# A change to a kernel

A Trainium2 kernel in raw Bass. Each change is traced through the code before it is run; then its result is given, and at the end why.

## The inputs

From the reference program:

~~~python
kernel_name = 'mk_lm_tower_d2_tok_ids256_r4_20ade0'
~~~

The reference program's inputs, by name, type and shape:

~~~text
x: int32 [2, 2048]
L0_tok_ple_table: float32 [32000, 512]
L0_attn_ln1_g: float32 [64]
L0_attn_ln1_b: float32 [64]
L0_attn_qkv_w: float32 [64, 192]
L0_attn_qkv_b: float32 [192]
L0_attn_bias_table: float32 [1023]
L0_attn_scale: float32 []
L0_attn_proj_w: float32 [64, 64]
L0_attn_proj_b: float32 [64]
L0_attn_ln2_g: float32 [64]
L0_attn_ln2_b: float32 [64]
L0_ffn_gate_w: float32 [64, 8]
L0_ffn_gate_b: float32 [8]
L0_ffn_w1: float32 [8, 64, 256]
L0_ffn_b1: float32 [8, 256]
L0_ffn_w2: float32 [8, 256, 64]
L0_ffn_b2: float32 [8, 64]
L1_attn_Wq: float32 [64, 64]
L1_attn_Wk: float32 [64, 64]
L1_attn_Wv: float32 [64, 64]
L1_attn_Wo: float32 [64, 64]
L1_ffn_Wq_pk: float32 [64, 512]
L1_ffn_pk_keys: float32 [2, 64, 8, 32]
L1_ffn_Wq: float32 [64, 512]
L1_ffn_keys_table: float32 [32768, 64]
L1_ffn_values_table: float32 [32768, 64]
L1_ffn_Wo: float32 [512, 64]
~~~

## The kernel

This version passes the check below. Parts that the changes do not touch are left out, as marked.

~~~python
from contextlib import ExitStack
import concourse.bass as bass
from concourse import mybir
ALU = mybir.AluOpType
ACT = mybir.ActivationFunctionType
AX = mybir.AxisListType
F32 = mybir.dt.float32
BF16 = mybir.dt.bfloat16
I32 = mybir.dt.int32
U32 = mybir.dt.uint32
U16 = mybir.dt.uint16
P = 128
D = 64
B, N = 2, 2048
TILES = B * N // P
BT = N // P
CH = 512
# ... lines 18 to 21 left out
E, F = 8, 256
CAP = 5 * B * N // (4 * E)
HEADS, NK, TOPK = 8, 64, 16
REACH = N - P
WIDE = REACH + N
# ... lines 27 to 32 left out
def bcast(ap, axis, shape):
    return ap.unsqueeze(axis).to_broadcast(shape)
class Link:
    def __init__(self, eng, sem):
        self.eng, self.sem, self.n = eng, sem, 0
    def __call__(self, ins):
        self.mark(ins)
        self.wait()
    def mark(self, ins):
        self.n += 1
        ins.then_inc(self.sem, 1)
    def wait(self):
        self.eng.wait_ge(self.sem, self.n)
    def restart(self):
        self.eng.wait_ge(self.sem, self.n)
        self.eng.sem_clear(self.sem)
        self.n = 0
def hold(eng, started, sem, value):
    value = eng.to_reg(value)
    eng.wait_ge(started, 1)
    eng.wait_ge(sem, value)
def layer_norm(nc, dve, link, src, dst, sq, st, s_var, s_std, n, affine=None):
    full = [P, TILES, D]
# ... lines 56 to 60 left out
    nc.vector.tensor_scalar(st[:, 1, :], st[:, 1, :], 1.0 / D, EPS, ALU.mult, ALU.add).then_inc(s_var, 1)
# ... lines 62 to 66 left out
        link(nc.vector.tensor_tensor(dst, dst, bcast(gain, 1, full), ALU.mult))
        link(nc.vector.tensor_tensor(dst, dst, bcast(shift, 1, full), ALU.add))
def root(nc, act, st, s_var, s_std, n):
    act.wait_ge(s_var, n)
    nc.scalar.activation(st[:, 2, :], st[:, 1, :], ACT.Sqrt).then_inc(s_std, 1)
def build(nc, A, out):
    with ExitStack() as whole:
        def sb(name, shape, dt=F32, ctx=whole):
            return ctx.enter_context(nc.sbuf_tensor(name, shape, dt))
        def ps(name, shape, dt=F32, ctx=whole):
            return ctx.enter_context(nc.psum_tensor(name, shape, dt))
        def sem(name, ctx=whole):
            return ctx.enter_context(nc.semaphore(name))
        h = sb("h", [P, TILES, D])
        xn = sb("xn", [P, TILES, D])
        xT = sb("xT", [P, TILES * P])
        st = sb("st", [P, 4, TILES])
        ident = sb("ident", [P, P])
        ident16 = sb("ident16", [P, P], BF16)
# ... lines 86 to 91 stand in the diff
                for g in range(TILES // 4):
                    if g >= 2:
                        pe.wait_ge(s_cp, g - 1)
                    for k in range(4):
                        last = nc.tensor.transpose(tp[g % 2][0:D, k * P:(k + 1) * P], xn[:, 4 * g + k, :], ident[:, :])
                    last.then_inc(s_tr, 1)
            def on_act():
                for g in range(TILES // 4):
                    act.wait_ge(s_tr, g + 1)
                    nc.scalar.activation(xT[0:D, g * CH:(g + 1) * CH], tp[g % 2][0:D, :], ACT.Copy).then_inc(s_cp, 1)
            return on_pe if phase == "pe" else on_act
        with ExitStack() as c:
            ids = sb("ids", [P, TILES], I32, c)
            idf = sb("idf", [P, TILES], F32, c)
# ... lines 106 to 117 stand in the diff
                dve.wait_ge(s_ids, 16)
                link(nc.vector.tensor_copy(idf[:, :], ids[:, :]))
                link(nc.vector.tensor_scalar(wrap[:, :], idf[:, :], 0.0, float(VOCAB), ALU.is_lt, ALU.mult))
                link(nc.vector.tensor_tensor(idf[:, :], idf[:, :], wrap[:, :], ALU.add))
                link(nc.vector.tensor_scalar(idf[:, :], idf[:, :], 0.0, float(VOCAB - 1), ALU.max, ALU.min))
# ... lines 123 to 129 stand in the diff
            def _(pool):
                nc.gpsimd.iota(rci[:, :], [[P, BT]], base=0, channel_multiplier=1).then_inc(s_iota, 1)
                nc.gpsimd.memset(ident[:, :], 0.0).then_inc(s_fill, 1)
                nc.gpsimd.memset(ident16[:, :], 0.0).then_inc(s_fill, 1)
                nc.gpsimd.memset(causal[:, :], 0.0).then_inc(s_fill, 1)
                pool.wait_ge(s_fill, 3)
                nc.gpsimd.affine_select(out=ident[:, :], in_=ident[:, :], compare_op=ALU.not_equal, fill=1.0,
                                        base=0, pattern=[[-1, P]], channel_multiplier=1)
                nc.gpsimd.affine_select(out=ident16[:, :], in_=ident16[:, :], compare_op=ALU.not_equal, fill=1.0,
                                        base=0, pattern=[[-1, P]], channel_multiplier=1)
                nc.gpsimd.affine_select(out=causal[:, :], in_=causal[:, :], compare_op=ALU.is_ge, fill=FAR,
                                        base=REACH, pattern=[[-1, WIDE]], channel_multiplier=1).then_inc(s_started, 1)
                pool.wait_ge(s_rows, 1)
                for t in range(TILES):
                    pool.indirect_dma_start(h[:, t, :], None, A["ple"],
                                            bass.IndirectOffsetOnAxis(ap=rows[:, t:t + 1], axis=0)).then_inc(s_tok, 16)
                pool.wait_ge(s_tok, 16 * TILES)
        def biased_attention(c, load, w0, wp, qkb, v_bias, proj_bias, table, scale, dest):
# ... lines 148 to 163 left out
            with ExitStack() as cc:
                s_w, s_qk, s_qkc, s_v, s_vc, s_pad = (sem("a0" + n, cc) for n in ("s_w", "s_qk", "s_qkc", "s_v", "s_vc", "s_pad"))
# ... lines 166 to 168 left out
                def _(sp):
                    for dst, src in load:
                        sp.dma_start(dst, src).then_inc(s_w, 16)
                    sp.wait_ge(s_w, 16 * nload)
                @block.tensor
                def _(pe):
                    pe.wait_ge(s_w, 16 * nload)
                    pe.wait_ge(s_pad, 1)
                    for g in range(TILES * P // CH):
                        if g >= 2:
                            pe.wait_ge(s_qkc, 2 * (g - 1))
                        nc.tensor.matmul(tp[g % 2][:, :], w0[:, 0:2 * D], xT[:, g * CH:(g + 1) * CH],
                                         start=True, stop=True).then_inc(s_qk, 1)
                    for g in range(TILES // 8):
                        for k in range(8):
                            last = nc.tensor.matmul(S[:, g * CH + k * D:g * CH + (k + 1) * D],
                                                    xT[:, (8 * g + k) * P:(8 * g + k + 1) * P], w0[:, 2 * D:3 * D],
                                                    start=True, stop=True)
                        last.then_inc(s_v, 1)
                @block.scalar
                def _(act):
                    for g in range(TILES * P // CH):
                        act.wait_ge(s_qk, g + 1)
                        for k, dst in ((0, qT), (1, kT)):
                            nc.scalar.activation(dst[0:D, g * CH:(g + 1) * CH], tp[g % 2][k * D:(k + 1) * D, :],
                                                 ACT.Identity, bias=qkb[:, k:k + 1]).then_inc(s_qkc, 1)
                @block.vector
                def _(dve):
                    nc.vector.memset(w0[D:P, :], 0.0).then_inc(s_pad, 1)
                    for pad in (kT, qs[0], qs[1]):
                        nc.vector.memset(pad[D:P, :], 0.0)
                    for g in range(TILES // 8):
                        dve.wait_ge(s_v, g + 1)
                        nc.vector.tensor_tensor(v[:, 8 * g:8 * g + 8, :], S[:, g * CH:(g + 1) * CH].rearrange("p (k d) -> p k d", d=D),
                                                bcast(v_bias, 1, [P, 8, D]), ALU.add).then_inc(s_vc, 1)
            names = "s_qs s_scores s_read s_max s_prob s_tp s_tpc s_o s_ob s_obt s_obs s_proj s_link s_done"
            (s_qs, s_scores, s_read, s_max, s_prob, s_tp, s_tpc, s_o, s_ob, s_obt, s_obs, s_proj, s_link,
             s_done) = (sem("a0" + n, c) for n in names.split())
# ... lines 207 to 223 left out
            def _(act):
                nc.scalar.preload_act_table(ACT.Exp)
                def stage(j, k):
                    nc.scalar.activation(qs[k][0:D, :], qT[:, bass.ds((2 * j + k) * P, P)], ACT.Copy).then_inc(s_qs, 1)
# ... lines 228 to 231 left out
                def turn_over(i):
                    act.wait_ge(s_obt, i + 1)
                    nc.scalar.activation(obT[:, :], OT, ACT.Copy).then_inc(s_obs, 1)
                def item(j, k, first, more):
# ... lines 236 to 240 left out
                    for q in range(NCH):
                        act.wait_ge(s_tp, NCH * i + q + 1)
                        nc.scalar.activation(probT[:, q * CH:(q + 1) * CH], tp[q % 2][:, :], ACT.Copy).then_inc(s_tpc, 1)
# ... lines 244 to 251 left out
            def _(pe):
# ... lines 253 to 260 left out
                def turn_over(i):
                    hold(pe, s_started, s_ob, i + 1)
                    nc.tensor.transpose(OT, ob[:, :], ident[:, :]).then_inc(s_obt, 1)
# ... lines 264 to 295 left out
            def _(dve):
# ... lines 297 to 323 left out
        def relu_attention(c, w3):
            TG = CH // P
            GROUPS = BT // TG
# ... lines 327 to 344 left out
            def _(sp):
                sp.dma_start(w3[0:D, :, :], A["L1_attn_wT"]).then_inc(s_w, 16)
            @block.gpsimd
            def _(pool):
                nc.gpsimd.memset(tri[:, :], 1.0).then_inc(s_fill, 1)
                pool.wait_ge(s_fill, 1)
                nc.gpsimd.affine_select(out=tri[:, :], in_=tri[:, :], compare_op=ALU.is_ge, fill=0.0,
                                        base=0, pattern=[[1, P]], channel_multiplier=-1).then_inc(s_tri, 1)
            @block.tensor
            def _(pe):
                def scores(b, g):
                    for m in range(TG * (g + 1)):
                        first = max(m - TG * g, 0) * P
# ... lines 358 to 396 left out
                with pe.Fori(0, B) as b:
                    for g in range(NCH):
                        nc.tensor.matmul(S[:, g * CH:(g + 1) * CH], w3[:, 0:2, :].rearrange("c a d -> c (a d)"),
                                         xT[:, bass.ds(b * N + g * CH, CH)], start=True, stop=True).then_inc(s_qk, 1)
# ... lines 401 to 415 left out
            def _(act):
                nc.scalar.preload_act_table(ACT.Relu)
                def turned(b, g):
                    act.wait_ge(s_obt, b * GROUPS + g + 1)
                    nc.scalar.activation(obT[:, :], OT[0:D, :], ACT.Copy).then_inc(s_obs, 1)
                with act.Fori(0, B) as b:
                    for g in range(NCH):
                        act.wait_ge(s_qk, b * NCH + g + 1)
                        for k, to in enumerate((qT, kT)):
                            nc.scalar.activation(to[0:D, g * CH:(g + 1) * CH], S[k * D:(k + 1) * D, g * CH:(g + 1) * CH],
                                                 ACT.Copy).then_inc(s_qkc, 1)
                    for g in range(GROUPS):
                        for m in range(TG * g):
                            act.wait_ge(s_scores, b * BLOCKS + below(g) + TG * g + m + 1)
                            nc.scalar.activation(probT[g % 2][:, m, :], S[:, m % NCH * CH:(m % NCH + 1) * CH],
                                                 ACT.Relu).then_inc(s_relu, 1)
# ... lines 432 to 436 left out
            def _(dve):
                nc.vector.memset(w3[D:P, :, :], 0.0).then_inc(s_pad, 1)
# ... lines 439 to 445 left out
                def divided(b, g):
                    dve.wait_ge(s_o, b * GROUPS + g + 1)
                    nc.vector.tensor_tensor(ob[:, :, :], O[:, 0:TG * D].rearrange("p (u d) -> p u d", d=D),
                                            bcast(rc[:, TG * g:TG * (g + 1)], 2, [P, TG, D]), ALU.mult).then_inc(s_ob, 1)
                def residual(b, g):
                    dve.wait_ge(s_proj, b * GROUPS + g + 1)
                    at = h[:, bass.ds(b * BT + TG * g, TG), :]
                    nc.vector.tensor_tensor(at, PR[:, 0:TG * D].rearrange("p (u d) -> p u d", d=D), at,
                                            ALU.add).then_inc(s_res, 1)
# ... lines 455 to 473 left out
        def norm_block(name, c, src, affines, dst=None, add_to=None, load=(), transpose=True):
            sq = sb(name + "sq", [P, TILES, D], F32, c)
            tp = [ps(f"{name}tp{k}", [P, CH], F32, c) for k in range(2)]
            s_w, s_var, s_std, s_norm, s_tr, s_cp, s_link = (sem(name + n, c) for n in (
                "s_w", "s_var", "s_std", "s_norm", "s_tr", "s_cp", "s_link"))
            block = c.enter_context(nc.Block())
            if load:
                @block.sync
                def _(sp):
                    for to, frm in load:
                        sp.dma_start(to, frm).then_inc(s_w, 16)
            @block.vector
            def _(dve):
                link = Link(dve, s_link)
                if load:
                    dve.wait_ge(s_w, 16 * len(load))
                at = src
                for n, affine in enumerate(affines):
                    layer_norm(nc, dve, link, at, xn[:, :, :], sq[:, :, :], st, s_var, s_std, n + 1, affine)
                    at = xn[:, :, :]
                if add_to is not None:
                    link(nc.vector.tensor_tensor(add_to, add_to, xn[:, :, :], ALU.add))
                nc.vector.memset(sq[:, 0, 0:1], 0.0).then_inc(s_norm, 1)
            @block.scalar
            def _(act):
                for n in range(len(affines)):
                    root(nc, act, st, s_var, s_std, n + 1)
                if transpose:
                    transposed("act", None, act, tp, s_norm, s_tr, s_cp)()
            if transpose:
                @block.tensor
                def _(pe):
                    transposed("pe", pe, None, tp, s_norm, s_tr, s_cp)()
        with ExitStack() as l0:
# ... lines 508 to 516 left out
            with ExitStack() as c:
                line = sb("line", [P, LX], F32, c)
                s_line, s_long, s_out, s_back, s_fill = (sem(n, c) for n in (
# ... lines 520 to 523 left out
                def _(sp):
                    sp.dma_start(line[:, 0:known], A["L0_attn_bias_table"].partition_broadcast(P)).then_inc(s_line, 16)
                    sp.wait_ge(s_long, 1)
                    sp.dma_start(shear.rearrange("(p n) -> p n", n=LX), line[:, :]).then_inc(s_out, 16)
                    sp.wait_ge(s_out, 16)
                    sp.dma_start(table[:, 0:1024], shear[0:P * (LX - 1)].rearrange("(p n) -> p n", n=LX - 1)[:, P - 1:P - 1 + 1024]
                                 ).then_inc(s_back, 16)
                @block.vector
                def _(dve):
                    dve.wait_ge(s_line, 16)
                    nc.vector.tensor_copy(line[:, known:LX], line[:, known - 1:known].to_broadcast([P, LX - known])).then_inc(s_long, 1)
                    dve.wait_ge(s_back, 16)
                    nc.vector.tensor_copy(table[:, 1024:WIDE], table[:, 1023:1024].to_broadcast([P, WIDE - 1024])).then_inc(s_fill, 1)
# ... lines 537 to 548 left out
            with ExitStack() as c:
                norm_block("n1", c, ao[:, :, :], [(vecs[:, 4, :], vecs[:, 5, :])], add_to=h[:, :, :], transpose=False)
        with ExitStack() as c:
            norm_block("n2", c, h[:, :, :], [None])
        with ExitStack() as moe:
            gw = sb("gw", [P, E], F32, moe)
            gb = sb("gb", [P, E], F32, moe)
            w1 = sb("w1", [P, E * F], F32, moe)
            w2 = sb("w2", [P, E, 2, D], F32, moe)
            b1 = sb("b1", [P, 2 * E], F32, moe)
            b2 = sb("b2", [P, E * D], F32, moe)
            rank = sb("rank", [P, E], F32, moe)
            ranki = sb("ranki", [P, E], I32, moe)
            upto = sb("upto", [P, P], F32, moe)
            ones = sb("ones", [P, P], F32, moe)
            lg = sb("lg", [P, TILES, E], F32, moe)
            pr = sb("pr", [P, TILES, E], F32, moe)
            one = sb("one", [P, TILES, E], F32, moe)
            run = [sb(f"run{k}", [P, TILES, E], F32, moe) for k in range(2)]
# ... lines 568 to 573 stand in the diff
                pc = ps("pc", [P, 2, TILES * E], F32, c)
                s_w, s_lg, s_sub, s_exp, s_one, s_cum, s_link, s_tri, s_rank, s_pad = (sem("m" + n, c) for n in (
                    "s_w", "s_lg", "s_sub", "s_exp", "s_one", "s_cum", "s_link", "s_tri", "s_rank", "s_pad"))
                block = c.enter_context(nc.Block())
                loads = [(gw[0:D, :], A["L0_ffn_gate_w"]), (gb[:, :], A["L0_ffn_gate_b"].partition_broadcast(P)),
                         (w1[0:D, :].rearrange("d (e f) -> d e f", e=E), A["L0_ffn_w1"].rearrange("e d f -> d e f")),
                         (w2[:, :, :, :].rearrange("p e a d -> p (e a) d"),
                          A["L0_ffn_w2"].rearrange("e (a p) d -> p (e a) d", p=P)),
                         (b1[:, :], A["b1_cols"]), (b2[:, :], A["L0_ffn_b2"].rearrange("e d -> (e d)").partition_broadcast(P))]
                @block.sync
                def _(sp):
                    for to, frm in loads:
                        sp.dma_start(to, frm).then_inc(s_w, 16)
# ... lines 587 to 593 stand in the diff
                    nc.gpsimd.affine_select(out=upto[:, :], in_=upto[:, :], compare_op=ALU.is_ge, fill=0.0,
                                            base=0, pattern=[[1, P]], channel_multiplier=-1).then_inc(s_tri, 1)
                @block.tensor
                def _(pe):
                    pe.wait_ge(s_w, 16 * len(loads))
                    pe.wait_ge(s_pad, 1)
                    for t in range(TILES):
                        last = nc.tensor.matmul(pl[:, t * E:(t + 1) * E], xT[:, t * P:(t + 1) * P], gw[:, :],
                                                start=True, stop=True)
                    last.then_inc(s_lg, 1)
                    pe.wait_ge(s_tri, 3)
                    pe.wait_ge(s_one, 1)
                    flat = one[:, :, :].rearrange("p t e -> p (t e)")
                    nc.tensor.matmul(pc[:, 0, :], upto[:, :], flat, start=True, stop=True)
                    nc.tensor.matmul(pc[:, 1, :], ones[:, :], flat, start=True, stop=True).then_inc(s_cum, 1)
                @block.scalar
                def _(act):
                    act.wait_ge(s_sub, 1)
                    nc.scalar.activation(pr[:, :, :], lg[:, :, :], ACT.Exp).then_inc(s_exp, 1)
                @block.vector
                def _(dve):
                    link = Link(dve, s_link)
# ... lines 616 to 621 stand in the diff
                    link(nc.vector.tensor_tensor(lg[:, :, :], pl[:, :].rearrange("p (t e) -> p t e", e=E),
                                                 bcast(gb[:, :], 1, full), ALU.add))
                    link(nc.vector.tensor_reduce(t0[:, :], lg[:, :, :], AX.X, ALU.max))
                    nc.vector.tensor_tensor(lg[:, :, :], lg[:, :, :], bcast(t0[:, :], 2, full), ALU.subtract).then_inc(s_sub, 1)
                    dve.wait_ge(s_exp, 1)
                    link(nc.vector.tensor_reduce(t1[:, :], pr[:, :, :], AX.X, ALU.add))
                    link(nc.vector.reciprocal(t1[:, :], t1[:, :]))
                    link(nc.vector.tensor_tensor(pr[:, :, :], pr[:, :, :], bcast(t1[:, :], 2, full), ALU.mult))
                    link(nc.vector.tensor_reduce(t0[:, :], pr[:, :, :], AX.X, ALU.max))
                    link(nc.vector.tensor_tensor(lg[:, :, :], pr[:, :, :], bcast(t0[:, :], 2, full), ALU.is_equal))
                    link(nc.vector.tensor_tensor(lg[:, :, :], lg[:, :, :], bcast(rank[:, :], 1, full), ALU.mult))
                    link(nc.vector.tensor_reduce(t1[:, :], lg[:, :, :], AX.X, ALU.max))
                    nc.vector.tensor_tensor(one[:, :, :], lg[:, :, :], bcast(t1[:, :], 2, full), ALU.is_equal).then_inc(s_one, 1)
                    dve.wait_ge(s_cum, 1)
                    link(nc.vector.tensor_copy(run[0][:, :, :], pc[:, 1, :].rearrange("p (t e) -> p t e", e=E)))
                    at, step = 0, 1
                    while step < TILES:
                        nc.vector.tensor_copy(run[1 - at][:, 0:step, :], run[at][:, 0:step, :])
                        link(nc.vector.tensor_tensor(run[1 - at][:, step:, :], run[at][:, step:, :],
                                                     run[at][:, 0:TILES - step, :], ALU.add))
                        at, step = 1 - at, 2 * step
                    link(nc.vector.tensor_tensor(gate[:, :, :], run[at][:, :, :],
# ... lines 644 to 724 stand in the diff
            w3 = sb("w3", [P, 4, D], F32, c)
            relu_attention(c, w3)
        with ExitStack() as c:
            norm_block("n4", c, h[:, :, :], [None])
        with ExitStack() as c:
            memory(nc, A, out, c, sb, ps, sem, h, xT, ident, ident16, causal, s_started)
def memory(nc, A, out, c, sb, ps, sem, h, xT, ident, ident16, causal, s_started):
    W = 2 * D
    RING = 4
    CREDIT = RING
    keys = sb("keys", [P, HEADS // 2, N], F32, c)
    vals = sb("vals", [P, BT, HEADS, D], F32, c)
    rowbuf = [sb(f"rowbuf{r}", [P, TOPK, W], F32, c) for r in range(RING)]
    prob = [sb(f"prob{k}", [P, N], F32, c) for k in range(2)]
    probT = sb("probT", [P, N], F32, c)
    wq = sb("wq", [D, HEADS * D], F32, c)
    wo = sb("wo", [P, 4, D], F32, c)
    msim = sb("msim", [D, HEADS * 2 * NK], F32, c)
# ... lines 743 to 775 left out
    with ExitStack() as cc:
# ... lines 777 to 779 left out
        s_w, s_m, s_mc, s_zero, s_iota = (sem("p" + n, cc) for n in ("s_w", "s_m", "s_mc", "s_zero", "s_iota"))
        block = cc.enter_context(nc.Block())
# ... lines 782 to 784 left out
        def _(sp):
            for to, frm in loads:
                sp.dma_start(to, frm).then_inc(s_w, 16)
        @block.tensor
        def _(pe):
            pe.wait_ge(s_w, 16 * len(loads))
            for m in range(HEADS * 2):
                last = nc.tensor.matmul(pm[:, m * NK:(m + 1) * NK], wd[:, m, :], kd[:, m, :], start=True, stop=True)
            last.then_inc(s_m, 1)
        @block.scalar
        def _(act):
            act.wait_ge(s_m, 1)
            for k in range(2):
                nc.scalar.activation(msim[:, k * CH:(k + 1) * CH], pm[:, k * CH:(k + 1) * CH], ACT.Copy).then_inc(s_mc, 1)
        @block.gpsimd
        def _(pool):
            nc.gpsimd.iota(headi[:, :, :], [[NK * NK, HEADS], [0, TOPK]], base=0, channel_multiplier=0).then_inc(s_iota, 1)
            nc.gpsimd.iota(placei[:, :], [[1, NC]], base=0, channel_multiplier=0).then_inc(s_iota, 1)
            nc.gpsimd.memset(vals[:, :, :, :], 0.0).then_inc(s_zero, 1)
        @block.vector
        def _(dve):
            dve.wait_ge(s_iota, 2)
            nc.vector.tensor_copy(headrow[:, :, :], headi[:, :, :])
            nc.vector.tensor_copy(place[:, :], placei[:, :])
            for few, at, n in FEW:
                nc.vector.tensor_copy(placefew[:, few:few + n], placei[:, at:at + n])
            nc.vector.memset(keys[:, :, :], 0.0)
            for k in range(2):
                nc.vector.memset(qs[k][(1 - k) * D:(2 - k) * D, :], 0.0)
# ... lines 814 to 818 left out
    s_xs, s_xsim, s_sim, s_top, s_q, s_qs, s_acc, s_kt, s_key, s_scores, s_max, s_prob, s_tp, s_tpc, s_o, s_rinv, s_ob = (
        sem("q" + n, c) for n in "s_xs s_xsim s_sim s_top s_q s_qs s_acc s_kt s_key s_scores s_max s_prob s_tp s_tpc s_o s_rinv s_ob".split())
    s_obt, s_obtc, s_pr, s_res, s_out, s_diff, s_wexp, s_row, s_scaled, s_link = (
        sem("q" + n, c) for n in "s_obt s_obtc s_pr s_res s_out s_diff s_wexp s_row s_scaled s_link".split())
    s_rows = [sem(f"s_rows{r}", c) for r in range(RING)]
# ... lines 824 to 829 left out
    block = c.enter_context(nc.Block())
# ... lines 831 to 839 left out
    def _(pool):
        def tile(j, k, first, more):
            t = 2 * j + k
            for hd in range(HEADS):
                if hd % HH == 0:
                    hold(pool, s_started, s_row, 2 * t + hd // HH + 1)
                hold(pool, s_started, s_acc, t * HEADS + hd + 1 - RING + CREDIT)
                for m in range(TOPK):
                    pool.indirect_dma_start(rowbuf[hd % RING][:, m, :], None, A["memory"],
                                            bass.IndirectOffsetOnAxis(ap=row[k][:, hd, m:m + 1], axis=0)
                                            ).then_inc(s_rows[hd % RING], 16)
        turns(pool, tile)
    @block.sync
    def _(sp):
        def tile(j, k, first, more):
            t = 2 * j + k
            sp.wait_ge(s_res, t + 1)
            sp.dma_start(out[bass.ds(t, 1), :, :].rearrange("a p d -> p (a d)"),
                         h[:, bass.ds(t, 1), :].rearrange("p a d -> p (a d)")).then_inc(s_out, 16)
        turns(sp, tile)
        sp.wait_ge(s_out, 16 * TILES)
    @block.scalar
    def _(act):
        nc.scalar.preload_act_table(ACT.Exp)
        def stage(t, k):
            nc.scalar.activation(xs[k][:, :], xT[0:D, bass.ds(t * P, P)], ACT.Copy).then_inc(s_xs, 1)
        def stage_ahead(t):
            nc.scalar.activation(xsim[:, :], xT[0:D, bass.ds(t * P, P)], ACT.Copy).then_inc(s_xsim, 1)
# ... lines 868 to 870 left out
        def scale_rows(t, k, hd):
            act.wait_ge(s_rows[hd % RING], 16 * TOPK * (t * (HEADS // RING) + hd // RING + 1))
# ... lines 873 to 880 left out
        def attend(n, hd):
            for q in range(NCH):
                act.wait_ge(s_tp, NCH * n + q + 1)
                nc.scalar.activation(probT[:, q * CH:(q + 1) * CH], tp[q % 2][:, :], ACT.Copy).then_inc(s_tpc, 1)
            act.wait_ge(s_rinv, n + 1)
            act.wait_ge(s_o, n + 1)
            nc.scalar.activation(ob[:, hd * D:(hd + 1) * D], O, ACT.Copy, scale=rinv[:, :]).then_inc(s_ob, 1)
        def output(t):
            act.wait_ge(s_obt, t + 1)
            nc.scalar.activation(obT[:, :], tp[0][:, :], ACT.Copy).then_inc(s_obtc, 1)
# ... lines 891 to 928 left out
    def _(pe):
# ... lines 930 to 996 left out
    def _(dve):
        link = Link(dve, s_link)
# ... lines 999 to 1018 left out
        def candidates():
# ... lines 1020 to 1022 left out
            at = 0
# ... lines 1024 to 1099 left out
        def output(t):
            dve.wait_ge(s_pr, t + 1)
            at = h[:, bass.ds(t, 1), :].rearrange("p a d -> p (a d)")
# ... lines 1103 to 1158 left out
~~~

## The check

Each version is built for the chip and then run in the instruction-level simulator with its race detector on. The run must end, and the outputs must be finite and agree with the reference within bounds. A version can fail by a data race, a semaphore race, a deadlock, NaN or inf, wrong values, a read of memory that it has not written, or a refusal by the build. The simulator fills memory that was never written with NaN and refuses most reads of bytes that still belong to an earlier tile.

## Change 1, to the kernel above

~~~diff
--- before.py
+++ after.py
@@ -86,6 +86,8 @@
         causal = sb("causal", [P, WIDE], BF16)
         rc = sb("rc", [P, BT])
         s_started = sem("s_started")
+        slots_in = nc.dram_tensor("slots_in", (E * CAP + B * N, D), F32, kind="Internal").ap()
+        slots_out = nc.dram_tensor("slots_out", (E * CAP, D), F32, kind="Internal").ap()
         def transposed(phase, pe, act, tp, s_norm, s_tr, s_cp):
             def on_pe():
                 pe.wait_ge(s_norm, 1)
@@ -106,12 +108,18 @@
             wrap = sb("wrap", [P, TILES], F32, c)
             rows = sb("rows", [P, TILES], U32, c)
             rci = sb("rci", [P, BT], I32, c)
-            s_ids, s_rows, s_link, s_tok, s_iota, s_fill = (sem(n, c) for n in (
-                "s_ids", "s_rows", "s_link0", "s_tok", "s_iota", "s_fill"))
+            s_ids, s_rows, s_link, s_tok, s_iota, s_fill, s_zero, s_clear = (sem(n, c) for n in (
+                "s_ids", "s_rows", "s_link0", "s_tok", "s_iota", "s_fill", "s_zero", "s_clear"))
             block = c.enter_context(nc.Block())
             @block.sync
             def _(sp):
                 sp.dma_start(ids[:, :], A["ids"]).then_inc(s_ids, 16)
+                sp.wait_ge(s_zero, 1)
+                part = E * CAP // 2
+                for k in range(2):
+                    sp.dma_start(slots_in[k * part:(k + 1) * part, :].rearrange("(p n) d -> p (n d)", p=P - D),
+                                 xT[D:P, 0:part * D // (P - D)]).then_inc(s_clear, 16)
+                sp.wait_ge(s_clear, 32)
             @block.vector
             def _(dve):
                 link = Link(dve, s_link)
@@ -123,7 +131,7 @@
                 nc.vector.tensor_scalar(rows[:, :], idf[:, :], float(PLE // D), float(PLE_START // D),
                                         ALU.mult, ALU.add).then_inc(s_rows, 1)
                 dve.wait_ge(s_iota, 1)
-                nc.vector.memset(xT[D:P, :], 0.0)
+                nc.vector.memset(xT[D:P, :], 0.0).then_inc(s_zero, 1)
                 link(nc.vector.tensor_scalar(rc[:, :], rci[:, :], 1.0, None, ALU.max))
                 link(nc.vector.reciprocal(rc[:, :], rc[:, :]))
             @block.gpsimd
@@ -568,6 +576,15 @@
             gate = sb("gate", [P, TILES, E], F32, moe)
             t0 = sb("t0", [P, TILES], F32, moe)
             t1 = sb("t1", [P, TILES], F32, moe)
+            keep = sb("keep", [P, TILES], F32, moe)
+            slot = sb("slot", [P, TILES], F32, moe)
+            put = sb("put", [P, TILES], U32, moe)
+            take = sb("take", [P, TILES], U32, moe)
+            weight = sb("weight", [P, TILES], F32, moe)
+            firsti = sb("firsti", [P, E], I32, moe)
+            first = sb("first", [P, E], F32, moe)
+            sparei = sb("sparei", [P, TILES], I32, moe)
+            spare = sb("spare", [P, TILES], F32, moe)
             full = [P, TILES, E]
             with ExitStack() as c:
                 pl = ps("pl", [P, TILES * E], F32, c)
@@ -587,7 +604,9 @@
                     sp.wait_ge(s_w, 16 * len(loads))
                 @block.gpsimd
                 def _(pool):
-                    nc.gpsimd.iota(ranki[:, :], [[-1, E]], base=E, channel_multiplier=0).then_inc(s_rank, 1)
+                    nc.gpsimd.iota(ranki[:, :], [[-1, E]], base=E, channel_multiplier=0)
+                    nc.gpsimd.iota(firsti[:, :], [[CAP, E]], base=-1, channel_multiplier=0)
+                    nc.gpsimd.iota(sparei[:, :], [[P, TILES]], base=E * CAP, channel_multiplier=1).then_inc(s_rank, 1)
                     nc.gpsimd.memset(upto[:, :], 1.0).then_inc(s_tri, 1)
                     nc.gpsimd.memset(ones[:, :], 1.0).then_inc(s_tri, 1)
                     pool.wait_ge(s_tri, 2)
@@ -616,6 +635,8 @@
                     nc.vector.memset(gw[D:P, :], 0.0).then_inc(s_pad, 1)
                     nc.vector.memset(w1[D:P, :], 0.0)
                     dve.wait_ge(s_rank, 1)
+                    nc.vector.tensor_copy(first[:, :], firsti[:, :])
+                    nc.vector.tensor_copy(spare[:, :], sparei[:, :])
                     link(nc.vector.tensor_copy(rank[:, :], ranki[:, :]))
                     dve.wait_ge(s_lg, 1)
                     dve.wait_ge(s_w, 16 * len(loads))
@@ -644,81 +665,128 @@
                                                  pc[:, 1, :].rearrange("p (t e) -> p t e", e=E), ALU.subtract))
                     link(nc.vector.tensor_tensor(gate[:, :, :], gate[:, :, :],
                                                  pc[:, 0, :].rearrange("p (t e) -> p t e", e=E), ALU.add))
-                    link(nc.vector.tensor_scalar(gate[:, :, :], gate[:, :, :], float(CAP), None, ALU.is_le))
                     link(nc.vector.tensor_tensor(gate[:, :, :], gate[:, :, :], one[:, :, :], ALU.mult))
-                    link(nc.vector.tensor_tensor(gate[:, :, :], gate[:, :, :], bcast(t0[:, :], 2, full), ALU.mult))
+                    link.mark(nc.vector.tensor_reduce(t1[:, :], gate[:, :, :], AX.X, ALU.add))
+                    link(nc.vector.tensor_tensor(lg[:, :, :], one[:, :, :], bcast(first[:, :], 1, full), ALU.mult))
+                    link.mark(nc.vector.tensor_scalar(keep[:, :], t1[:, :], float(CAP), None, ALU.is_le))
+                    link(nc.vector.tensor_reduce(slot[:, :], lg[:, :, :], AX.X, ALU.add))
+                    link.mark(nc.vector.tensor_tensor(weight[:, :], keep[:, :], t0[:, :], ALU.mult))
+                    link(nc.vector.tensor_tensor(slot[:, :], slot[:, :], t1[:, :], ALU.add))
+                    link(nc.vector.tensor_scalar(slot[:, :], slot[:, :], 0.0, float(E * CAP - 1), ALU.max, ALU.min))
+                    link.mark(nc.vector.tensor_tensor(take[:, :], slot[:, :], keep[:, :], ALU.mult))
+                    link(nc.vector.tensor_tensor(slot[:, :], slot[:, :], spare[:, :], ALU.subtract))
+                    link(nc.vector.tensor_tensor(slot[:, :], slot[:, :], keep[:, :], ALU.mult))
+                    link(nc.vector.tensor_tensor(put[:, :], slot[:, :], spare[:, :], ALU.add))
             with ExitStack() as c:
-                mid = [[sb(f"mid{k}{a}", [P, CH], F32, c) for a in range(2)] for k in range(2)]
+                RUN = CAP // P
+                REST = CAP - CH
+                xe = sb("xe", [P, E, RUN, D], F32, c)
+                xeT = sb("xeT", [P, E * CAP], F32, c)
+                mid = [sb(f"mid{k}", [P, 2, CAP], F32, c) for k in range(2)]
+                ye = sb("ye", [P, E, RUN, D], F32, c)
                 y = sb("y", [P, TILES, D], F32, c)
-                ye = [sb(f"ye{k}", [P, E, D], F32, c) for k in range(4)]
-                fine = sb("fine", [P, TILES * D], F32, c)
-                fini = sb("fini", [P, TILES * D], I32, c)
-                ph = [[ps(f"ph{k}{a}", [P, CH], F32, c) for a in range(2)] for k in range(2)]
-                py = ps("py", [P, 4, E * D], F32, c)
-                s_h, s_relu, s_y, s_taken, s_link, s_sum = (sem("x" + n, c) for n in (
-                    "s_h", "s_relu", "s_y", "s_taken", "s_link", "s_sum"))
+                CHUNK = 8
+                fine = sb("fine", [P, CHUNK * D], F32, c)
+                fini = sb("fini", [P, CHUNK * D], I32, c)
+                ph = [ps(f"ph{k}", [P, 3, CH], F32, c) for k in range(2)]
+                py = [ps(f"py{k}", [P, CH], F32, c) for k in range(2)]
+                s_pad, s_put, s_xe, s_turned, s_turnc, s_h, s_relu, s_y, s_ye, s_back, s_link = (
+                    sem("x" + n, c) for n in "s_pad s_put s_xe s_turned s_turnc s_h s_relu s_y s_ye s_back s_link".split())
+                s_take = [sem(f"xs_take{n}", c) for n in range(TILES // CHUNK)]
                 block = c.enter_context(nc.Block())
-                GROUPS = TILES // 4
+                def part(k, a):
+                    return ph[k][:, a, :], ph[k][:, 2, a * REST:(a + 1) * REST]
+                @block.gpsimd
+                def _(pool):
+                    for t in range(TILES):
+                        pool.indirect_dma_start(slots_in, bass.IndirectOffsetOnAxis(ap=put[:, t:t + 1], axis=0),
+                                                xn[:, t, :], None).then_inc(s_put, 16)
+                    pool.wait_ge(s_back, 16 * E)
+                    for t in range(TILES):
+                        pool.indirect_dma_start(y[:, t, :], None, slots_out,
+                                                bass.IndirectOffsetOnAxis(ap=take[:, t:t + 1], axis=0)).then_inc(s_take[t // CHUNK], 16)
+                @block.sync
+                def _(sp):
+                    sp.wait_ge(s_put, 16 * TILES)
+                    for e in range(E):
+                        sp.dma_start(xe[:, e, :, :].rearrange("p k d -> p (k d)"),
+                                     slots_in[e * CAP:(e + 1) * CAP, :].rearrange("(p k) d -> p (k d)", p=P)).then_inc(s_xe, 16)
+                        sp.wait_ge(s_xe, 16 * (e + 1))
+                    for e in range(E):
+                        sp.wait_ge(s_ye, e + 1)
+                        sp.dma_start(slots_out[e * CAP:(e + 1) * CAP, :].rearrange("(p k) d -> p (k d)", p=P),
+                                     ye[:, e, :, :].rearrange("p k d -> p (k d)")).then_inc(s_back, 16)
+                    sp.wait_ge(s_back, 16 * E)
                 @block.tensor
                 def _(pe):
-                    with pe.Fori(0, GROUPS) as g:
-                        def widen(e):
+                    def turn(g):
+                        pe.wait_ge(s_xe, 16 * ((4 * g + 3) // RUN + 1))
+                        if g >= 2:
+                            pe.wait_ge(s_turnc, g - 1)
+                        for i in range(4 * g, 4 * g + 4):
+                            last = nc.tensor.transpose(py[g % 2][0:D, i % 4 * P:(i % 4 + 1) * P], xe[:, i // RUN, i % RUN, :],
+                                                       ident[:, :])
+                        last.then_inc(s_turned, 1)
+                    def widen(e):
+                        for a in range(2):
+                            for to, at, n in zip(part(e % 2, a), (0, CH), (CH, REST)):
+                                last = nc.tensor.matmul(to, w1[:, e * F + a * P:e * F + (a + 1) * P],
+                                                        xeT[:, e * CAP + at:e * CAP + at + n], start=True, stop=True)
+                        last.then_inc(s_h, 1)
+                    def narrow(e):
+                        pe.wait_ge(s_relu, e + 1)
+                        if e >= 2:
+                            pe.wait_ge(s_ye, e - 1)
+                        for k in range(RUN):
                             for a in range(2):
-                                last = nc.tensor.matmul(ph[e % 2][a][:, :], w1[:, e * F + a * P:e * F + (a + 1) * P],
-                                                        xT[:, bass.ds(g * CH, CH)], start=True, stop=True)
-                            last.then_inc(s_h, 1)
-                        def narrow(e):
-                            pe.wait_ge(s_relu, g * E + e + 1)
-                            if e == 0:
-                                pe.wait_ge(s_taken, 4 * g + 4)
-                            for t in range(4):
-                                for a in range(2):
-                                    last = nc.tensor.matmul(py[:, t, e * D:(e + 1) * D], mid[e % 2][a][:, t * P:(t + 1) * P],
-                                                            w2[:, e, a, :], start=(a == 0), stop=(a == 1))
-                            if e == E - 1:
-                                last.then_inc(s_y, 1)
-                        widen(0)
-                        for e in range(E):
-                            if e + 1 < E:
-                                widen(e + 1)
-                            narrow(e)
+                                last = nc.tensor.matmul(py[e % 2][:, k * D:(k + 1) * D], mid[e % 2][:, a, k * P:(k + 1) * P],
+                                                        w2[:, e, a, :], start=(a == 0), stop=(a == 1))
+                        last.then_inc(s_y, 1)
+                    for g in range(E * RUN // 4):
+                        turn(g)
+                    pe.wait_ge(s_turnc, E * RUN // 4)
+                    pe.wait_ge(s_pad, 1)
+                    widen(0)
+                    for e in range(E):
+                        if e + 1 < E:
+                            widen(e + 1)
+                        narrow(e)
                 @block.scalar
                 def _(act):
                     nc.scalar.preload_act_table(ACT.Relu)
-                    with act.Fori(0, GROUPS) as g:
-                        for e in range(E):
-                            act.wait_ge(s_h, g * E + e + 1)
-                            for a in range(2):
-                                last = nc.scalar.activation(mid[e % 2][a][:, :], ph[e % 2][a][:, :], ACT.Relu,
+                    for g in range(E * RUN // 4):
+                        act.wait_ge(s_turned, g + 1)
+                        nc.scalar.activation(xeT[0:D, g * CH:(g + 1) * CH], py[g % 2][0:D, :], ACT.Copy).then_inc(s_turnc, 1)
+                    for e in range(E):
+                        act.wait_ge(s_h, e + 1)
+                        for a in range(2):
+                            for frm, at, n in zip(part(e % 2, a), (0, CH), (CH, REST)):
+                                last = nc.scalar.activation(mid[e % 2][:, a, at:at + n], frm, ACT.Relu,
                                                             bias=b1[:, 2 * e + a:2 * e + a + 1])
-                            last.then_inc(s_relu, 1)
+                        last.then_inc(s_relu, 1)
                 @block.vector
                 def _(dve):
                     link = Link(dve, s_link)
-                    nc.vector.memset(fine[:, 0:1], 0.0).then_inc(s_taken, 4)
-                    with dve.Fori(0, GROUPS) as g:
-                        dve.wait_ge(s_y, g + 1)
-                        for t in range(4):
-                            nc.vector.tensor_tensor(ye[t][:, :, :], py[:, t, :].rearrange("p (e d) -> p e d", e=E),
-                                                    b2[:, :].rearrange("p (e d) -> p e d", e=E), ALU.add).then_inc(s_taken, 1)
-                        dve.wait_ge(s_taken, 4 * g + 8)
-                        for t in range(4):
-                            link.mark(nc.vector.tensor_tensor(ye[t][:, :, :], ye[t][:, :, :],
-                                                              gate[:, bass.ds(4 * g + t, 1), :].rearrange("p a e -> p (a e)")
-                                                              .unsqueeze(2).to_broadcast([P, E, D]), ALU.mult))
-                        link.wait()
-                        for t in range(4):
-                            link.mark(nc.vector.tensor_reduce(y[:, bass.ds(4 * g + t, 1), :].rearrange("p a d -> p (a d)"),
-                                                              ye[t][:, :, :].rearrange("p e d -> p d e"), AX.X, ALU.add))
-                        link.restart()
-                    yf = y[:, :, :].rearrange("p t d -> p (t d)")
-                    yc = xn[:, :, :].rearrange("p t d -> p (t d)")
-                    link(nc.vector.tensor_scalar(fini[:, :], yf, 0.0, 0.0, ALU.mult, ALU.is_equal))
-                    link(nc.vector.tensor_tensor(fine[:, :], yf, yf, ALU.is_equal))
-                    link(nc.vector.tensor_scalar(yc, yf, -1e4, 1e4, ALU.max, ALU.min))
-                    link(nc.vector.tensor_tensor(yc, yc, fine[:, :], ALU.mult))
-                    link(nc.vector.copy_predicated(yc, fini[:, :], yf))
-                    nc.vector.tensor_tensor(h[:, :, :], h[:, :, :], xn[:, :, :], ALU.add).then_inc(s_sum, 1)
+                    nc.vector.memset(xeT[D:P, :], 0.0).then_inc(s_pad, 1)
+                    for e in range(E):
+                        dve.wait_ge(s_y, e + 1)
+                        nc.vector.tensor_tensor(ye[:, e, :, :], py[e % 2][:, 0:RUN * D].rearrange("p (k d) -> p k d", d=D),
+                                                bcast(b2[:, e * D:(e + 1) * D], 1, [P, RUN, D]), ALU.add).then_inc(s_ye, 1)
+                    for n in range(TILES // CHUNK):
+                        ts = slice(n * CHUNK, (n + 1) * CHUNK)
+                        yf = y[:, ts, :].rearrange("p t d -> p (t d)")
+                        yc = xn[:, ts, :].rearrange("p t d -> p (t d)")
+                        hf = h[:, ts, :].rearrange("p t d -> p (t d)")
+                        if n == 0:
+                            dve.wait_ge(s_put, 16 * TILES)
+                        dve.wait_ge(s_take[n], 16 * CHUNK)
+                        link(nc.vector.tensor_tensor(y[:, ts, :], y[:, ts, :], bcast(weight[:, ts], 2, [P, CHUNK, D]), ALU.mult))
+                        link.mark(nc.vector.tensor_scalar(fini[:, :], yf, 0.0, 0.0, ALU.mult, ALU.is_equal))
+                        link.mark(nc.vector.tensor_tensor(fine[:, :], yf, yf, ALU.is_equal))
+                        link(nc.vector.tensor_scalar(yc, yf, -1e4, 1e4, ALU.max, ALU.min))
+                        link(nc.vector.tensor_tensor(yc, yc, fine[:, :], ALU.mult))
+                        link(nc.vector.copy_predicated(yc, fini[:, :], yf))
+                        link(nc.vector.tensor_tensor(hf, hf, yc, ALU.add))
         with ExitStack() as c:
             norm_block("n3", c, h[:, :, :], [None])
         with ExitStack() as c:
~~~

### Trace

1. Hunks in order.
 - Head: DRAM `slots_in` (5120+4096 rows of 64) and `slots_out` (5120 rows).
 - First block: semaphores `s_zero`, `s_clear`; two DMAs from `xT[D:P]` into `slots_in`.
 - Memset of `xT[D:P]` now increments `s_zero`.
 - MoE tiles `keep, slot, put, take, weight, firsti, first, sparei, spare`.
 - Two iotas; `s_rank` moves to the third.
 - Two more `tensor_copy`.
 - Gate arithmetic becomes slot arithmetic.
 - Expert block rewritten: scatter, load, transpose, two matmul layers, store, gather, chunked clean-up.

2. Constants: `CAP = 5*4096//32` = 640, `E*CAP` = 5120, RUN = 5, REST = 128, TILES = 32.

3. Are all slots that are read written? `part` = 2560 rows = 163840 elements; over `P - D` = 64 partitions that is 2560 each, and the source is `xT[D:P, 0:2560]`. k=0 covers rows 0..2559, k=1 rows 2560..5119. The DMAs issue after `sp.wait_ge(s_zero, 1)`, carried by the memset, and `sp.wait_ge(s_clear, 32)` is the full total of both. The clear therefore lands before that block ends. Rows from 5120 up are only written.

4. Iotas: `firsti` = 640e-1; `sparei` = 5120+128t+p, at most 9215, the last row. Only the third increments `s_rank`. Can the first two be unfinished? Each Q7 core takes its share in order, and the Trainium skill says an instruction completes when all eight cores are done, so completion of the third covers the earlier two. On DVE, `first` and `spare` copies are unmarked, but the marked rank copy follows them, and their first readers come after many further waits.

5. Slot arithmetic. Before the new lines `gate` holds, at the chosen expert, the 1-based rank r. `t1` = r; its old value was last read by the `one` instruction, whose `s_one` precedes `s_cum`, on which DVE waited. `lg = one*first` and `t1` are both covered by the second line's wait, since Link counts all marks. `keep` = r<=640. `slot` = (640e-1)+r after its sum is waited. r=1, e=0 gives 0; r=640, e=7 gives 5119. A dropped token is clamped, then `take` = 0, `weight` = 0, and `put` = spare. Values stay below 2^24, so fp32 is exact, and U32 output from fp32 has the `rows` form.

6. Suspicion: `link.mark(... take ... slot*keep)` is followed with no wait by an instruction that rewrites `slot`. This is write-after-read on one engine, not read-after-write. Both are 32-element ops in program order on VectorE; likely the overwritten element was already consumed by the earlier instruction. The next `link` waits cover `take`. The skill's stale case concerns read-after-write only. Low risk remains in how the detector treats it.

7. Spaces. PSUM: `ph` 2 x 3 banks plus `py` 2 banks = 8; `pl`, `pc` left with their own stack, and the old version also used 4+4. SBUF inner: xe 10240, xeT 20480, mid 10240, ye 10240, y 8192, fine+fini 4096 = 63488 bytes; with about 42 KB outer and 22 KB MoE this is far below 208 KiB.

8. Scatter: for each t, 128 distinct `put` rows; kept slots are unique per expert by rank, spares unique by token. No destination repeats inside one DMA or between the 32 DMAs, so their lack of order is harmless. The one wait is 16*32 = 512, the complete total. A detector that took each destination as the whole tensor would object; the printed lines do not show that.

9. Loads: `s_xe` is waited after every DMA on sp, so PE's partial values 16, 32, ... have one meaning. turn(0) needs expert 0: 16; g=1 has i up to 7, expert 1: 32; g=9 has 39//5 = 7: 128. py[g%2] reuse: turn(2) waits `s_turnc` 1, turn(9) waits 8. Columns 4 x 128 fill one bank. `xeT` column 128(5e+k)+p holds row 640e+5p+k; the store uses the same (p k) view, and `narrow` puts k at column 64k, so the layout returns intact.

10. Expert loop. widen(0) follows `s_turnc` 10 and `s_pad`. K=128 rows: `w1[D:P]` was zeroed earlier and `xeT[D:P]` by the DVE memset. Output spans are 512 in bank a and 128 in bank 2; each is a single start/stop matmul, so clearing bits in the shared bank loses no partial sum.
 widen(2) reuses ph[0] after narrow(0) waited `s_relu` 1; widen(7) after narrow(5) waited 6. mid[0] at e=2: Act waits `s_h` 3, from widen(2), issued after narrow(0); the skill states matmuls complete in program order, so that read is over. narrow(2) waits `s_ye` 1, narrow(7) waits 6. The transposed py banks are released by `s_turnc` 10 before narrow(0). Act, DVE and PE thus work in different banks. No wait forms a cycle: narrow(e) needs Act at e, which needs only widen(e).

11. Return: `s_back` and each `s_take[n]` are awaited only at full totals, 128. Pool gathers after all eight stores landed. `y` is fully gathered before each chunk. `xn` is overwritten only after `s_put` 512, so the scatter source is finished. Chunk steps: fini and fine are both covered by the clip's wait; copy_predicated is waited before the next chunk rewrites `fini`. Dropped tokens read slot 0, finite, times 0.

12. Weighing: no fault was found on the printed lines. The riskiest access is the DRAM scatter into `slots_in`, closed by the distinct `put` rows and `sp.wait_ge(s_put, 16 * TILES)`; next is the `slot` rewrite of step 6. A clean run is forecast, with remaining doubt on the detector's view of those two.

Verdict before the run: it passes the check (chance of passing: 80 in 100).

### Result

The version passed the check.

## Why change 1 passed

A near version failed with a semaphore race:

~~~text
SemaphoreRace: DVE (I-2087) waits for semaphore $175 xs_take >= 128, which can be met by Pool (I-1685) (incremented it to 16), Pool (I-1688) (incremented it to 32), Pool (I-1691) (incremented it to 48), Pool (I-1694) (incremented it to 64), Pool (I-1697) (incremented it to 80), Pool (I-1700) (incremented it to 96), Pool (I-1703) (incremented it to 112), Pool (I-1706) (incremented it to 128) and also by Pool (I-1727) (incremented it to 240), Pool (I-1730) (incremented it to 256), Pool (I-1733) (incremented it to 272), Pool (I-1736) (incremented it to 288), Pool (I-1739) (incremented it to 304), Pool (I-1742) (incremented it to 320), Pool (I-1745) (incremented it to 336), Pool (I-1748) (increm [cut]
~~~

From that version to this one:

~~~diff
--- before.py
+++ after.py
@@ -691,7 +691,7 @@
                 ph = [ps(f"ph{k}", [P, 3, CH], F32, c) for k in range(2)]
                 py = [ps(f"py{k}", [P, CH], F32, c) for k in range(2)]
-                s_pad, s_put, s_xe, s_turned, s_turnc, s_h, s_relu, s_y, s_ye, s_back, s_take, s_link, s_sum = (
-                    sem("x" + n, c) for n in ("s_pad s_put s_xe s_turned s_turnc s_h s_relu s_y s_ye s_back s_take "
-                                              "s_link s_sum").split())
+                s_pad, s_put, s_xe, s_turned, s_turnc, s_h, s_relu, s_y, s_ye, s_back, s_link = (
+                    sem("x" + n, c) for n in "s_pad s_put s_xe s_turned s_turnc s_h s_relu s_y s_ye s_back s_link".split())
+                s_take = [sem(f"xs_take{n}", c) for n in range(TILES // CHUNK)]
                 block = c.enter_context(nc.Block())
                 def part(k, a):
@@ -705,5 +705,5 @@
                     for t in range(TILES):
                         pool.indirect_dma_start(y[:, t, :], None, slots_out,
-                                                bass.IndirectOffsetOnAxis(ap=take[:, t:t + 1], axis=0)).then_inc(s_take, 16)
+                                                bass.IndirectOffsetOnAxis(ap=take[:, t:t + 1], axis=0)).then_inc(s_take[t // CHUNK], 16)
                 @block.sync
                 def _(sp):
@@ -780,5 +780,5 @@
                         if n == 0:
                             dve.wait_ge(s_put, 16 * TILES)
-                        dve.wait_ge(s_take, 16 * CHUNK * (n + 1))
+                        dve.wait_ge(s_take[n], 16 * CHUNK)
                         link(nc.vector.tensor_tensor(y[:, ts, :], y[:, ts, :], bcast(weight[:, ts], 2, [P, CHUNK, D]), ALU.mult))
                         link.mark(nc.vector.tensor_scalar(fini[:, :], yf, 0.0, 0.0, ALU.mult, ALU.is_equal))
~~~

The easiest place to break is the gather that is consumed in chunks. Pool issues 32 gathers into `y` back to back, and DVE starts on tiles 0 to 7 while later gathers may still be in flight.

In the near version all of them incremented one `s_take`, and DVE waited for `16 * CHUNK * (n + 1)`: 128, 256, 384, 512. The message shows the wait for 128 being met by Pool I-1685 to I-1706, and also by I-1727 and later gathers. The printed list jumps from 128 to 240 and is cut, and the gap is unexplained. The message itself states the fault: increments of later gathers can also meet the wait.

The Trainium skill's DMA page gives the chip's reason: a DMA runs on up to 16 engines that finish independently. With a shared semaphore, a later DMA's early increments can fill an earlier one's count. It asks for one semaphore per in-flight slot.

Here `.then_inc(s_take[t // CHUNK], 16)` gives each of four semaphores exactly eight gathers, and `dve.wait_ge(s_take[n], 16 * CHUNK)` waits for 128, all it can ever reach. The other waits on Pool's indirect DMAs in this block, both `16 * TILES` on `s_put`, are also for the full total. The near version on a chip: not run.

The trace in hindsight. The forecast was right. Step 11 decided it with "each `s_take[n]` are awaited only at full totals, 128", though it did not say why a shared count would fail, and step 12 ranked two other places as riskiest.

Step 8 is false in "The one wait is 16*32 = 512": two waits take that value, `sp.wait_ge(s_put, 16 * TILES)` and `dve.wait_ge(s_put, 16 * TILES)`. Both are full totals, so its conclusion stands. Step 11 is false in "`y` is fully gathered before each chunk": `dve.wait_ge(s_take[n], 16 * CHUNK)` counts only the eight gathers of chunk n, whose tiles are all that the chunk reads.

The pass settles two doubts for the simulator only: the unordered scatters into `slots_in` were accepted, and so was the rewrite of `slot` behind the marked `take` in step 6. Step 8's remark on how a detector treats destinations was a guess.

To carry over. When a change consumes a run of in-flight DMAs in chunks, check that each wait equals the full total its semaphore can reach by then, or that every further increment is ordered after the increments the wait counts; without either, a partial count on one shared semaphore does not identify which DMAs have landed.
